# A change to a kernel

A Trainium2 kernel in raw Bass. Each change is traced through the code before it is run; then its result is given, and at the end why.

## The inputs

From the reference program:

~~~python
kernel_name = 'mk_recurrent_d1_jaxref_r4_1ce301'
~~~

The reference program's inputs, by name, type and shape:

~~~text
L0_attn_x: float32 [2, 2048, 256]
L0_attn_W_qkv: float32 [768, 256]
L0_attn_W_proj: float32 [256, 256]
L0_attn_b_proj: float32 [256]
L0_attn_ln_gamma: float32 [256]
L0_attn_ln_beta: float32 [256]
L0_attn_spatial_centers: float32 [256, 2]
L0_ffn_wqkv: float32 [2, 256, 1536]
L0_ffn_q_scale: float32 [2, 64]
L0_ffn_k_scale: float32 [2, 64]
L0_ffn_wo: float32 [2, 512, 256]
L0_ffn_ln_g: float32 [2, 256]
L0_ffn_ln_b: float32 [2, 256]
L0_ffn_w1: float32 [2, 256, 1364]
L0_ffn_b1: float32 [2, 1364]
L0_ffn_w2: float32 [2, 682, 256]
L0_ffn_b2: float32 [2, 256]
~~~

## The kernel

This version passes the check below. Parts that the changes do not touch are left out, as marked.

~~~python
from contextlib import ExitStack
import numpy as np
import concourse.bass as bass
from concourse import mybir
ACT = mybir.ActivationFunctionType
ALU = mybir.AluOpType
AX = mybir.AxisListType
F32 = mybir.dt.float32
F32R = mybir.dt.float32r
BF16 = mybir.dt.bfloat16
I32 = mybir.dt.int32
B, N, D = 2, 2048, 256
NT = N // 128
H, HD = 16, 16
# ... lines 15 to 23 left out
class Line:
    def __init__(self, sem):
        self.new_sem, self.ops, self.sem = sem, [], None
    def phase(self, name):
        self.before = self.last() if self.sem is not None else None
        self.sem, self.n = self.new_sem(name), 0
    def do(self, fn, *waits):
        self.n += 1
        self.ops.append((waits, fn, self.sem, 1))
        return (self.sem, self.n)
    def plain(self, fn):
        self.ops.append(((), fn, None, 0))
    def last(self):
        return (self.sem, self.n) if self.n else self.before
    def hold(self, *waits):
        self.ops.append((waits, None, None, 0))
# ... lines 40 to 43 left out
    def emit(self, eng):
        seen = {}
        for waits, fn, sem, inc in self.ops:
            for w in waits:
                if w is not None and w[1] > seen.get(w[0], 0):
                    seen[w[0]] = w[1]
                    eng.wait_ge(w[0], w[1])
            if sem == "branch":
# ... lines 52 to 54 left out
                before = dict(seen)
            elif sem == "join":
                taken.__exit__(None, None, None)
                seen = before
            elif sem is not None:
                fn(eng).then_inc(sem, inc)
            elif fn is not None:
                fn(eng)
class Queue(Line):
    def __init__(self):
        self.ops, self.landed = [], {}
    def load(self, sem, out, in_, *waits):
        self.landed[sem] = self.landed.get(sem, 0) + 16
        self.ops.append((waits, lambda e: e.dma_start(out, in_), sem, 16))
        return (sem, self.landed[sem])
def build(nc, i, out):
    ctx = ExitStack()
    sb = lambda name, shape, dt=F32, c=ctx: c.enter_context(nc.sbuf_tensor(name, shape, dt))
    sem = lambda name: ctx.enter_context(nc.semaphore(name))
    ps = [ctx.enter_context(nc.psum_tensor(f"ps{n}", [128, 1024], F32)) for n in range(4)]
    def bank(n):
        return ps[n // 2][:, 512 * (n % 2):512 * (n % 2) + 512]
    pe, act, dve, pool = (Line(lambda ph, n=n: sem(f"{n}_{ph}")) for n in ("pe", "act", "dve", "pool"))
    sp = Queue()
# ... lines 79 to 89 stand in the diff
    qk3 = dr("qk3", [2, 3, 256, B * N], BF16)
    mrow = dr("mrow", [3, B, H, N], BF16)
    mrow2 = dr("mrow2", [3, B, H, N], BF16)
    s_d = dr("s_d", [B * N, D])
    dmax_d = dr("dmax_d", [128])
    xs_d = [dr(f"xs{n}", [B, N + 1, 128]) for n in range(2 * DEPTH)]
    R = sb("R", [128, B, NT, D])
    ident = sb("ident", [128, 128])
    zero = sb("zero", [1, 128])
    flag = sb("flag", [1, 1], I32)
# ... lines 100 to 103 left out
    def xs_store(n, b, t, count, wait):
        s = s_xsw[n][b][t // count % 2]
        l = sp.load(s, xs_d[n][b, 1 + 128 * t:1 + 128 * (t + count), :].rearrange("(j p) d -> p j d", p=128),
                    R[:, b, t:t + count, 128:256], wait, (s, sp.landed[s]) if s in sp.landed else None)
# ... lines 108 to 113 left out
    def rsqrt_bits(r, v, tmp, *wait):
        d = dve.do(lambda e: e.tensor_scalar(r.bitcast(I32), v.bitcast(I32), 1, None, op0=ALU.logical_shift_right), *wait)
        d = dve.do(lambda e: e.tensor_scalar(r.bitcast(I32), r.bitcast(I32), -1.0, float(0x5F3759DF), op0=ALU.mult, op1=ALU.add), d)
        for _ in range(3):
            d = pool.do(lambda e: e.tensor_tensor(tmp, r, r, op=ALU.mult), d)
            d = pool.do(lambda e: e.tensor_tensor(tmp, tmp, v, op=ALU.mult), d)
            d = pool.do(lambda e: e.tensor_scalar(tmp, tmp, -0.5, 1.5, op0=ALU.mult, op1=ALU.add), d)
            d = pool.do(lambda e: e.tensor_tensor(r, r, tmp, op=ALU.mult), d)
        return d
    def rsqrt_start(r, v, tmp, wait):
        a = act.do(lambda e: e.activation(tmp, v, ACT.Ln, scale=65536.0), wait)
        return act.do(lambda e: e.activation(r, tmp, ACT.Exp, scale=-0.5, bias=eight[0:r.shape[0], :]), a, eight_set)
    def rsqrt_end(r, v, tmp, a):
        d = dve.do(lambda e: e.scalar_tensor_tensor(tmp, r, -0.5, r, op0=ALU.mult, op1=ALU.mult), a)
        d = dve.do(lambda e: e.tensor_tensor(tmp, tmp, v, op=ALU.mult), d)
        return dve.do(lambda e: e.scalar_tensor_tensor(r, tmp, 1.5, r, op0=ALU.add, op1=ALU.mult), d)
    def split(raw, hi, lo, wait, engine=None):
# ... lines 131 to 133 left out
    phase("A")
# ... lines 135 to 143 left out
    KM = sb("KM", [128, B], F32, cv)
    ccol = sb("ccol", [128, 3, 2], F32, cv)
    dm, dsc, dgt = (sb(name, [128, 1], F32, cv) for name in ("dm", "dsc", "dgt"))
    scratch = lambda at, n: SBs[:, at:at + n, :].rearrange("p a n -> p (a n)")
    NS = [scratch(14, 2), scratch(0, 2)]
    NB = [scratch(at, 1).bitcast(BF16) for at in (13, 2)]
    crow = SBs[:, 3:5, :]
    dx, dy, dt_ = SBs[:, 5:8, :], SBs[:, 8:11, :], SBs[:, 11:14, :]
    dmr = SBs[:, 14, 0:128]
    ca = ExitStack()
    sa = lambda name, shape, dt=F32: sb(name, shape, dt, ca)
    S3 = [sa(f"S3{n}", [128, 3, 512], BF16) for n in range(4)]
    WH = sa("WH", [128, 2, 768], F32R)
    WL = sa("WL", [128, 2, 768], F32R)
    Wraw = sa("Wraw", [128, 2, 768])
    XH = [sa(f"XH{n}", [128, 2, 512], F32R) for n in range(2)]
    XL = [sa(f"XL{n}", [128, 2, 512], F32R) for n in range(2)]
    onesr = sa("onesr", [128, 4, 128])
    onesb = sa("onesb", [128, 4, 128], F32R)
    SQ = [sa(f"SQ{n}", [128, 512], F32R) for n in range(2)]
    RR = [sa(f"RR{n}", [128, 512]) for n in range(3)]
    st = [sa(f"st{n}", [128, 4, 6]) for n in range(2)]
    ve = [sa(f"ve{n}", [128, 4]) for n in range(2)]
    rs = [sa(f"rs{n}", [128, 4]) for n in range(2)]
    tm = [sa(f"tm{n}", [128, 4]) for n in range(2)]
    zb = sa("zb", [16, N], BF16)
    sx = [sem(f"x{c}") for c in range(11)]
    s_w = sem("w")
    s_c = [sem(f"c{n}") for n in range(4)]
    s_s3 = [sem(f"s3{n}") for n in range(4)]
    s_mz = sem("mz")
    s_mr = [sem(f"mr{b}") for b in range(B)]
    s_dm = [sem(f"dm{n}") for n in range(2)]
# ... lines 177 to 184 left out
    lid = sp.load(s_c[0], ident[:, :], i["ident"])
# ... lines 186 to 197 left out
    for b in range(B):
        ns_set = pool.do(lambda e, b=b: e.memset(NS[b], 1.0))
    km_set = pool.do(lambda e: e.memset(KM[:, :], 1.0))
# ... lines 201 to 203 left out
    for b in range(B):
        for s in (1, 2):
            mz = sp.load(s_mz, mrow[s, b], zb[:, :], z2)
    done = {}
    def past(stage, c):
        return done[stage, c] if c >= 0 else None
    uses, freed, held = [], {}, {}
    def next_bank(use):
        uses.append(use)
        n = len(uses) - 1
        return bank(2 + n % 5), freed[uses[n - 5]] if n >= 5 else None
    def w_split(n):
# ... lines 216 to 219 left out
    def ones_round(_):
        done["ones"] = act.do(lambda e: e.activation(onesb[:, :, :], onesr[:, :, :], ACT.Copy), lon)
    def x_stats(c):
        b, t0 = divmod(4 * c, NT)
        p = c % 2
        for j in range(4):
            d = dve.do(lambda e, j=j: e.bn_stats(st[p][:, j, :], R[:, b, t0 + j, :]), xl[c, j], past("x_norm", c - 2))
        for j in range(4):
            a = dve.do(lambda e, j=j: e.bn_aggr(mv[:, 4 * c + j, :], st[p][:, j, :]), d)
        done["x_stats", c] = dve.do(lambda e: e.tensor_scalar(ve[p][:, :], mv[:, 4 * c:4 * c + 4, 1], LN_EPS, None, op0=ALU.add), a)
    def x_rsqrt(c):
        p = c % 2
        done["x_rsqrt", c] = rsqrt_start(rs[p][:, :], ve[p][:, :], tm[p][:, :], done["x_stats", c])
    def x_norm(c):
        b, t0 = divmod(4 * c, NT)
        p = c % 2
        d = rsqrt_end(rs[p][:, :], ve[p][:, :], tm[p][:, :], done["x_rsqrt", c])
        for j in range(4):
            done["x_norm", c, j] = done["x_norm", c] = dve.do(lambda e, j=j: e.tensor_scalar(
                R[:, b, t0 + j, :], R[:, b, t0 + j, :], mv[:, 4 * c + j, 0:1], rs[p][:, j:j + 1],
                op0=ALU.subtract, op1=ALU.mult), d)
        xs_store(0, b, t0, 4, done["x_norm", c])
    def x_t(n):
        c, kf = divmod(n, 2)
        b, t0 = divmod(4 * c, NT)
        for j in range(4):
            w = pe.do(lambda e, j=j: e.transpose(
                bank(kf)[:, 128 * j:128 * j + 128], R[:, b, t0 + j, 128 * kf:128 * kf + 128], ident[:, :]),
                done["x_norm", c, j], lid, past("x_lo", n - 2))
        done["x_t", n] = w
    def x_hi(n):
        c, kf = divmod(n, 2)
        done["x_hi", n] = act.do(lambda e: e.activation(XH[c % 2][:, kf, :], bank(kf), ACT.Copy),
                                 done["x_t", n], past("qk_mm", 4 * c - 5), past("v_mm", 2 * c - 3))
    def x_lo(n):
        c, kf = divmod(n, 2)
        done["x_lo", n] = dve.do(lambda e: e.tensor_tensor(
            XL[c % 2][:, kf, :], bank(kf), XH[c % 2][:, kf, :].bitcast(F32), op=ALU.subtract),
            done["x_hi", n], past("qk_mm", 4 * c - 5), past("v_mm", 2 * c - 3))
    W2 = (WH, WL)
    def three(c, out, part, lhs, rhs, free):
        for n, (w, x, kf) in enumerate(((0, 0, 0), (0, 0, 1), (1, 0, 0), (1, 0, 1), (0, 1, 0), (0, 1, 1))):
            d = pe.do(lambda e, a=lhs(w, x, kf), b=rhs(w, x, kf), n=n: e.matmul(out, a, b, start=(n == 0), stop=(n == 5)),
                      done["x_lo" if x else "x_hi", 2 * c + kf], done["w", part][w], free)
        return d
    def qk_mm(u):
# ... lines 266 to 269 left out
        done["qk_mm", u] = three(c, gb, m // 2, lambda w, x, kf: W2[w][:, kf, 128 * m:128 * m + 128], lambda w, x, kf: X2[x][:, kf, :], free)
    def qk_scale(u):
        return 0.25 if u % 4 < 2 else 1.0
    def qk_sq(u):
        gb = held["qk", u]
        done["qk_sq", u] = act.do(lambda e: e.activation(SQ[u % 2][:, :], gb, ACT.Square, scale=qk_scale(u)),
                                  done["qk_mm", u], past("norm_mm", u - 2))
    def qk_1(u):
        gb = held["qk", u]
        done["qk_1", u] = act.do(lambda e: e.activation(S3[u % 4][:, 0, :], gb, ACT.Copy, scale=qk_scale(u)),
                                 done["qk_mm", u], past("stored", u - 4))
    def qk_rest(u):
        gb = held["qk", u]
        freed["qk", u] = done["qk_rest", u] = dve.do(lambda e: e.scalar_tensor_tensor(
            RR[u % 3][:, :], gb, qk_scale(u), S3[u % 4][:, 0, :], op0=ALU.mult, op1=ALU.subtract),
            done["qk_sq", u], done["qk_1", u], past("qk_3", u - 3))
    def qk_2(u):
        done["qk_2", u] = act.do(lambda e: e.activation(S3[u % 4][:, 1, :], RR[u % 3][:, :], ACT.Copy), done["qk_rest", u])
    def qk_3(u):
        c, m = divmod(u, 4)
        done["qk_3", u] = pool.do(lambda e: e.tensor_tensor(
            S3[u % 4][:, 2, :], RR[u % 3][:, :], S3[u % 4][:, 1, :], op=ALU.subtract), done["qk_2", u], done.get("kones0"))
# ... lines 292 to 294 left out
    def norm_mm(u):
        c, m = divmod(u, 4)
        done["norm_mm", u] = pe.do(lambda e: e.matmul(bank(7), onesb[:, m, :], SQ[u % 2][:, :], start=(m == 0), stop=(m == 3)),
                                   done["qk_sq", u], done["ones"], past("norm_max", c - 1))
    def norm_max(c):
        b, n = divmod(c, 4)
        dve.do(lambda e: e.tensor_scalar(NS[b][32 * n:32 * n + 16, :], bank(7)[0:16, :], 1e-9, 4e9, op0=ALU.max, op1=ALU.min),
               done["norm_mm", 4 * c + 3], ns_set)
        done["norm_max", c] = dve.do(lambda e: e.tensor_reduce(MX[:, c:c + 1], bank(7)[32:48, :], AX.X, ALU.max), done["norm_mm", 4 * c + 3])
    def v_mm(n):
        c, j2 = divmod(n, 2)
        X2 = (XH[c % 2], XL[c % 2])
        gb, free = next_bank(("v", n))
        held["v", n] = gb
        for jj in range(2):
            j = 2 * j2 + jj
            w = three(c, gb[:, 256 * jj:256 * jj + 256], 2, lambda w, x, kf: X2[x][:, kf, 128 * j:128 * j + 128],
                      lambda w, x, kf: W2[w][:, kf, 512:768], free)
        done["v_mm", n] = w
    def v_raw(n):
        c, j2 = divmod(n, 2)
        gb = held["v", n]
# ... lines 317 to 332 stand in the diff
        flat = lambda v: v.rearrange("p a n -> p (a n)")
        def differences(j):
            dve.do(lambda e: e.tensor_scalar(dx[:, j, :], crow[:, 0, :], ccol[:, j, 0:1], None, op0=ALU.subtract), lcr, lcc)
            done["d"] = dve.do(lambda e: e.tensor_scalar(dy[:, j, :], crow[:, 1, :], ccol[:, j, 1:2], None, op0=ALU.subtract))
        def squares():
            d = pool.do(lambda e: e.tensor_tensor(flat(dx), flat(dx), flat(dx), op=ALU.mult), done["d"])
            d = pool.do(lambda e: e.tensor_tensor(flat(dy), flat(dy), flat(dy), op=ALU.mult), d)
            done["d"] = pool.do(lambda e: e.tensor_tensor(flat(dx), flat(dx), flat(dy), op=ALU.add), d)
        def roots():
            d = dve.do(lambda e: e.tensor_scalar(flat(dx), flat(dx), 1e-24, None, op0=ALU.max), done["d"])
            d = rsqrt_bits(flat(dy), flat(dx), flat(dt_), d, done["shift_stored", 0])
            done["d"] = pool.do(lambda e: e.tensor_tensor(flat(dx), flat(dx), flat(dy), op=ALU.mult), d)
# ... lines 345 to 348 left out
        def scale():
            d = dve.do(lambda e: e.tensor_reduce(dm[:, :], dmr, AX.X, ALU.max), done["d"])
            dve.do(lambda e: e.tensor_scalar(dgt[:, :], dm[:, :], 1e-6, -0.1, op0=ALU.is_gt, op1=ALU.mult), d)
            d = dve.do(lambda e: e.tensor_scalar(dsc[:, :], dm[:, :], 1e-6, None, op0=ALU.max), d)
            d = dve.do(lambda e: e.reciprocal(dsc[:, :], dsc[:, :]), d)
            done["d"] = dve.do(lambda e: e.tensor_tensor(dsc[:, :], dsc[:, :], dgt[:, :], op=ALU.mult), d)
        def bias():
            a = act.do(lambda e: e.activation(EB[:, :, :], dx, ACT.Exp, scale=dsc[:, :]), done["d"])
            done["bias"] = dve.do(lambda e: e.memset(EB[0:1, 0, :], 1.0), a)
        return [lambda j=j: differences(j) for j in range(3)] + [squares, roots, greatest, scale, bias]
    def stack_pieces(QS, KS, n, gi, shift, *waits):
        b, g = divmod(gi, 4)
# ... lines 361 to 365 left out
        pieces.append(lambda: sp.load(s_q[n], QS[96:99, :, :], shift[:, b, 4 * g:4 * g + 4, :], *waits))
        return pieces
    def load_stack(*args):
        landed = [piece() for piece in stack_pieces(*args)]
        return landed[-1], landed[-2]
    def first_stack(n):
        if n == 0:
            done["pieces"] = stack_pieces(QS0, KS0, 0, 0, mrow, *[done["stored", u] for u in range(12, 16)], done["shift_stored", 0], mz, done["kones0"])
        l = done["pieces"][n]()
        if n >= 11:
            done["stack", n] = l
    place = ((x_stats, (-1.52,)), (x_rsqrt, (-1.12,)), (x_norm, (-1.03,)), (x_t, (-.41, -.364)), (x_hi, (-.297, -.17)), (x_lo, (-.226, -.097)),
# ... lines 378 to 386 stand in the diff
    for at, stage, n in sorted(todo, key=lambda s: s[0]):
# ... lines 388 to 394 stand in the diff
        KS = (KS0, sm("KS1", [128, 4, N], BF16))
        NP = 6
        P = [sm(f"P{n}", [128, 1024]) for n in range(NP)]
        OC = sm("OC", [128, 2, N])
        SH = sm("SH", [128, 512])
        RC = sm("RC", [128, 512])
        gamB = sm("gamB", [128, D])
        betB = sm("betB", [128, D])
        bpB = sm("bpB", [128, D])
        wp = sm("wp", [128, 2, D])
# ... lines 405 to 407 left out
        lim2 = sm("lim2", [128, 2])
# ... lines 409 to 416 left out
        if not first:
            pool.do(lambda e: e.memset(KS[0][96:128, :, :], 1.0))
        kones = pool.do(lambda e: e.memset(KS[1][96:128, :, :], 1.0))
        loads = {}
        s_free = [None] * 2
        def load_stacks(gi):
            n = gi % 2
            loads[gi] = load_stack(QS[n], KS[n], n, gi, shift, *waits(gi), s_free[n])
        if first:
            loads[0] = first
        else:
            load_stacks(0)
        lm1 = sp.load(s_m, gamB[:, :], i["ln_gamma"].partition_broadcast(128))
        sp.load(s_m, betB[:, :], i["ln_beta"].partition_broadcast(128))
        sp.load(s_m, bpB[:, :], i["b_proj"].partition_broadcast(128))
        sp.load(s_m, half[:, :], i["half"])
# ... lines 433 to 441 stand in the diff
        oc_free = {}
        beside = {}
        def later(k, fn):
            beside.setdefault(k, []).append(fn)
        def base_sums(t):
            b, t = divmod(t, NT)
            d = dve.do(lambda e: e.bn_stats(st2[t % 2][:, :], R[:, b, t, :]))
            base_done["sums"] = dve.do(lambda e: e.bn_aggr(mv2[:, t, :], st2[t % 2][:, :]), d)
        def base_var(_):
# ... lines 451 to 455 left out
        def base(t):
            b, t = divmod(t, NT)
            v = SBs[:, t, :]
            d = dve.do(lambda e: e.tensor_scalar(v, R[:, b, t, :], mv2[:, t, 0:1], rs2[:, t:t + 1], op0=ALU.subtract, op1=ALU.mult),
                       base_done["rsqrt"], stored.get(4 * (b - 1) + t // 4), *base_waits)
            p = pool.do(lambda e: e.tensor_tensor(v, v, gamB[:, :], op=ALU.mult), d, lm)
# ... lines 462 to 464 left out
        def scores(k):
            gi, r = divmod(k, 64)
            c, j = chunks[r // 16], r % 16
            n = gi % 2
            for p in range(2):
                s = slots.pop(0)
                slots.append(s)
                for h in range(2):
                    hh = 2 * p + h
# ... lines 474 to 484 stand in the diff
                    a = dve.do(lambda e, v=v, np_=np_: e.tensor_tensor(
                        v, v, EB[0:np_, j:j + 1, :].to_broadcast([np_, 2, 256]), op=ALU.mult), a)
                exp_done[k, p] = (a, u)
            if r == 63:
                s_free[n] = w
                if gi + 2 < 8:
                    load_stacks(gi + 2)
        def values(k):
            gi, r = divmod(k, 64)
            b, g = divmod(gi, 4)
# ... lines 495 to 498 left out
            for hh in range(4):
# ... lines 500 to 502 left out
                w = pe.do(lambda e, hh=hh, lhs=lhs, u=u: e.matmul(
                    bank(acc)[32 * hh:32 * hh + 32, :], lhs, P[u][:, 512 * (hh % 2):512 * (hh % 2) + 512],
                    start=(j == 0), stop=(j == 15), skip_group_check=True), a, v1, accfree[acc - 6])
# ... lines 506 to 508 left out
        post = {}
        def divide(k, wait):
            gi, r = divmod(k, 64)
            b, g = divmod(gi, 4)
# ... lines 513 to 516 left out
            def sums():
                d = dve.do(lambda e: e.stream_shuffle(SH[:, :], bank(acc), [15 if odd else 16] * 32), wait, post.get("end"))
                post["sums"] = dve.do(lambda e: e.tensor_scalar(SH[:, :], SH[:, :], 1e-30, None, op0=ALU.max), d)
            def least():
                dve.do(lambda e: e.tensor_reduce(lims[:, 0, m:m + 1], SH[:, :], AX.X, ALU.min), post["sums"])
            def greatest():
                post["lims"] = dve.do(lambda e: e.tensor_reduce(lims[:, 1, m:m + 1], SH[:, :], AX.X, ALU.max), post["sums"])
            def ratio():
                post["ratio"] = dve.do(lambda e: e.reciprocal(RC[:, :], SH[:, :]), post["sums"], post.get("end"))
            def scale():
                if not odd:
                    d = dve.do(lambda e: e.scalar_tensor_tensor(o, bank(acc), half[:, 0:1], RC[:, :], op0=ALU.mult, op1=ALU.mult),
                               post["ratio"], lm, oc_free.get(c))
                else:
                    d = dve.do(lambda e: e.scalar_tensor_tensor(SH[:, :], bank(acc), half[:, 1:2], RC[:, :], op0=ALU.mult, op1=ALU.mult),
                               post["ratio"], post["lims"])
                accfree[acc - 6] = post["end"] = d
            def both():
                post["end"] = dve.do(lambda e: e.tensor_tensor(o, o, SH[:, :], op=ALU.add), post["end"])
            k += LAG
            steps = [sums, ratio, least, greatest, scale] + ([both] if odd else [])
            if m < 31:
                for x, fn in zip((2, 3, 5, 6, 7, 8), steps):
                    later(k + x, fn)
# ... lines 541 to 543 left out
                    fn()
            if g == 3:
                for tt in range(4):
                    later(k + tt, lambda tt=tt: project(b, c, tt))
        projected = {}
        def project(b, c, tt):
            if tt == 0:
                projected["slot"] = slots.pop(0)
            s = projected["slot"]
            t = 4 * c + tt
# ... lines 554 to 565 stand in the diff
        base_waits = begin(later) if begin else []
        for b in range(B):
            k0 = 36 + 256 * b + 20 * b
            for t in range(NT):
                later(k0 + t, lambda t=t, b=b: base_sums(NT * b + t))
                later(k0 + 22 + 2 * t, lambda t=t, b=b: base(NT * b + t))
            later(k0 + NT + 1, lambda: base_var(0))
            later(k0 + NT + 2, lambda: base_rsqrt(0))
            later(k0 + NT + 4, lambda: base_rsqrt_end(0))
        if end:
            end(later, lambda: s_free[0])
        for k in range(512 + LAG + 20):
            if k < 512:
                scores(k)
            if LAG <= k < 512 + LAG:
                values(k - LAG)
            for fn in beside.pop(k, ()):
                fn()
# ... lines 584 to 590 stand in the diff
        d = dve.do(lambda e: e.tensor_tensor(flag[:, :], limr[:, 0:1], limr[:, 1:2], op=ALU.mult), d)
        cm.close()
        return written, d
    def maxima():
        cx = ExitStack()
        sx_ = lambda name, shape, dt=F32: sb("X" + name, shape, dt, cx)
        QS = [sx_(f"QS{n}", [128, 4, N], BF16) for n in range(2)]
        KS = [sx_(f"KS{n}", [128, 4, N], BF16) for n in range(2)]
        mx = [sx_(f"mx{n}", [128, 4, NT]) for n in range(2)]
        mx2 = [sx_(f"mx2{n}", [128, 4, NT]) for n in range(2)]
# ... lines 601 to 604 left out
        sfree, mxfree, nmfree, done = [None] * 2, [None] * 2, [None] * 2, []
# ... lines 606 to 608 left out
        for gi in range(8):
            b, g = divmod(gi, 4)
            n = gi % 2
            for dst, part, w in ((QS, QPART, 0), (KS, KPART, 1)):
                for x in range(6):
                    src = qk3[w, part[x], 64 * g:64 * g + 64, b * N:b * N + N].rearrange("(h d) n -> d h n", d=16)
                    l = sp.load(s_q[n], dst[n][16 * x:16 * x + 16, :, :], src, sfree[n])
            for h in range(4):
                for qt in range(NT):
# ... lines 618 to 623 left out
                    for c in range(2):
                        d = dve.do(lambda e, f=f, c=c, h=h, qt=qt, n=n: e.tensor_reduce(
                            (mx if c == 0 else mx2)[n][:, h, qt:qt + 1], ps[2 * f + c][:, :], AX.X, ALU.max), w, mxfree[n])
                    bfree[f] = d
            sfree[n] = w
# ... lines 629 to 631 left out
            pb = ps[2 * f][0:64, 0:128]
            w = pe.do(lambda e, n=n, pb=pb: e.transpose(pb, mx[n][:, :, :].rearrange("p h t -> p (h t)"), ident[:, :]), d, bfree[f])
            mxfree[n] = w
            d = dve.do(lambda e, n=n, pb=pb: e.tensor_scalar(NM[n][:, 0, :], pb, -1.0, None, op0=ALU.mult), w, nmfree[n])
            d = dve.do(lambda e, n=n, pb=pb: e.scalar_tensor_tensor(rr[:, :], pb, -1.0, NM[n][:, 0, :], op0=ALU.mult, op1=ALU.subtract), d, rfree)
# ... lines 637 to 641 left out
        sp.hold(*nmfree)
# ... lines 643 to 654 left out
    def split_piece(raw, hi, lo, wait, first, second):
        a = first.do((lambda e: e.activation(hi, raw, ACT.Copy)) if first is act else (lambda e: e.tensor_copy(hi, raw)), wait)
        return [a, second.do(lambda e: e.tensor_tensor(lo, raw, hi.bitcast(F32), op=ALU.subtract), a)]
    def split_weights(layer, n, first, second=dve):
        if n < 8:
            k, c = n // 4, slice(384 * (n % 4), 384 * (n % 4) + 384)
            weights["split", layer, n] = split_piece(Wraw2[:, k, c], Wh[:, k, c], Wl[:, k, c], weights["w", layer], first, second)
        else:
            weights["split", layer, n] = split_piece(Oraw[:, n - 8, :], Oh[:, n - 8, :], Ol[:, n - 8, :], weights["o", layer], first, second)
    def first_weights(later, freed):
        later(449, lambda: load_weights(0, freed()))
        for n in range(WPIECES):
# ... lines 667 to 682 stand in the diff
        l.branch(flag, flag_set, *after, *s_written)
    phase("X")
    shifts = maxima()
    phase("Y")
    again, _ = attention("Y", mrow2, lambda gi: shifts)
    phase("W")
    again += load_weights(0)
    for n in range(WPIECES):
        split_weights(0, n, dve)
# ... lines 692 to 695 left out
    sp.landed = known
    weights.update(split_before)
    cv.close()
    phase("L")
    exp_and_ln()
    class Area:
        def __init__(self, at, size):
            self.at, self.end = at, at + size
        def new(self, name, shape, dt=F32):
            t = nc.alloc_sbuf_tensor_at(name, shape, dt, offset=self.at)
            self.at += (int(np.prod(shape[1:])) * 4 + 31) // 32 * 32
            assert self.at <= self.end, name
            return t
    KB = 1024
# ... lines 710 to 737 left out
    begin = Area(keep.at, 30 * KB)
    head = Area(begin.at, begin.end - begin.at)
    R2 = [begin.new(f"R2{n}", [128, 128]) for n in range(3)]
    hh = [begin.new(f"hh{n}", [128, 256], F32R) for n in range(2)]
    hl = [begin.new(f"hl{n}", [128, 256], F32R) for n in range(2)]
    sq = [begin.new(f"sq{n}", [128, 16, LD]) for n in range(2)]
    qa = [begin.new(f"qa{n}", [128, LH, 2, 32]) for n in range(2)]
    qb = begin.new("qb", [128, LH, 2, 32])
    kr = [begin.new(f"kr{n}", [128, LH, 2, 32]) for n in range(2)]
    ka = [begin.new(f"ka{n}", [128, LH, 2, 32]) for n in range(2)]
    kb = begin.new("kb", [128, LH, 2, 32])
    vals = Area(begin.end, 12 * KB)
# ... lines 750 to 752 left out
    rest = Area(vals.end, 46 * KB)
# ... lines 754 to 756 left out
    tail = Area(rest.at + 2 * KB, rest.end - rest.at - 2 * KB)
# ... lines 758 to 763 left out
    assert rest.end <= nc.sbuf_usable_end
# ... lines 765 to 804 left out
    def rotate(line, out, src, n, t, *waits):
        for a in range(2):
            d = line.do(lambda e, a=a: e.tensor_tensor(
                out[:, :, a, :], src[:, :, 1 - a, :], table(n, t)[:, a:a + 1, :].to_broadcast([128, LH, 32]), op=ALU.mult), *waits)
# ... lines 809 to 818 left out
    def scale_table(layer, n):
        for m in range(4):
            src = (qsB if m % 2 == 0 else qsS)[:, m // 2:m // 2 + 1, :, :].to_broadcast([128, 4, 2, 32])
            v = tab[:, m, 4 * n:4 * n + 4, :].rearrange("p t (a d) -> p t a d", a=2)
            ready["tab", layer, n] = pool.do(lambda e, v=v, src=src: e.tensor_tensor(v, v, src, op=ALU.mult),
# ... lines 824 to 838 left out
    def attention_layer(layer, T, before, before_kl, before_scores):
        done, freed, held, users = {}, {}, {}, {}
        uses = [0]
        def past(stage, x):
            return done[stage, x] if x >= 0 else None
        def next_bank(use):
            n = 0 if use[0] == "o" and use[1] >= NI - 3 else uses[0] % 3
            uses[0] += 1
            free = freed[users[n]] if n in users else None
# ... lines 848 to 850 left out
        def load_r2(x):
            b, t = tile(x)
            xs = [xs_stored[2 * layer, b, y] for y in (t - 1, t) if y >= 0]
            r2_load[x] = sp.load(s_r2[layer][x % 3], R2[x % 3][:, :], xs_d[2 * layer][b, 128 * t:128 * t + 128, :],
                                 *xs, past("h_t", x - 3), *before())
        def h_t(x):
# ... lines 857 to 859 left out
            pe.do(lambda e: e.transpose(gb[:, 0:128], R[:, b, t, 0:128], ident[:, :]), free, R_done[b, t], *before())
            w = pe.do(lambda e: e.transpose(gb[:, 128:256], R2[x % 3][:, :], ident[:, :]), r2_load[x])
            done["h_t", x] = w
        def h_hi(x):
            gb = held["h", x]
            done["h_hi", x] = act.do(lambda e: e.activation(hh[x % 2][:, :], gb, ACT.Copy), done["h_t", x], past("v_mm", x - 2), *before())
        def h_lo(x):
            gb = held["h", x]
            freed["h", x] = done["h_lo", x] = dve.do(lambda e: e.tensor_tensor(
                hl[x % 2][:, :], gb, hh[x % 2][:, :].bitcast(F32), op=ALU.subtract), done["h_hi", x], past("v_mm", x - 2), *before())
        def project(x, name, part):
# ... lines 871 to 874 left out
            for kf in range(2):
                for y, (l, r) in enumerate(((0, 0), (0, 1), (1, 0))):
                    w = pe.do(lambda e, a=H2[l][:, 128 * kf:128 * kf + 128], c=W2[r][:, kf, 512 * part:512 * part + 512],
                              z=3 * kf + y: e.matmul(gb, a, c, start=(z == 0), stop=(z == 5)),
# ... lines 879 to 890 left out
        def k_sq(x):
            gb = held["k", x]
            freed["k", x] = done["k_sq", x] = act.do(lambda e: e.activation(
# ... lines 894 to 898 left out
        def q_rot(x):
# ... lines 900 to 902 left out
            dve.do(lambda e: e.tensor_tensor(qa[n][:, :, :, :], src, whole(0, t), op=ALU.mult),
                   done["q_sq", x], ready["tab", layer, t // 4], past("q_t", x - 2))
            freed["q", x] = done["q_rot", x] = rotate(dve, qb, src, 1, t, past("q_add", x - 1))
# ... lines 906 to 909 left out
        def v_raw(x):
            b, t = tile(x)
            gb = held["v", x]
            freed["v", x] = done["v_raw", x] = act.do(lambda e: e.activation(
# ... lines 914 to 926 left out
        def n_end(x):
            n = x % 2
            d = done["n_end", x] = rsqrt_end(sr[n][:, :], ss[n][:, :], sn[n][:, :], done["n_start", x])
            done["q_scale", x] = dve.do(lambda e: e.tensor_scalar(nr[x % 4][:, :], sr[n][:, 0:8], -8.0, None, op0=ALU.mult), d)
        def k_scale(x):
            n = x % 2
            k2 = kr[n][:, :, :, :].rearrange("p h a d -> p h (a d)")
            done["k_scale", x] = pool.do(lambda e: e.tensor_tensor(
                k2, k2, sr[n][:, 8:16].unsqueeze(2).to_broadcast([128, LH, LD]), op=ALU.mult), done["n_end", x], done["k_raw", x])
        def k_rot(x):
            b, t = tile(x)
            n = x % 2
            pool.do(lambda e: e.tensor_tensor(ka[n][:, :, :, :], kr[n][:, :, :, :], whole(2, t), op=ALU.mult),
# ... lines 940 to 945 left out
        def heads_t(x, name, src, ready):
            gb, free = next_bank((name, x))
            held[name, x] = gb.rearrange("p (a q) -> p a q", a=4)
            for p in range(4):
                w = pe.do(lambda e, p=p: e.transpose(
                    gb[:, 128 * p:128 * p + 128], src[:, 2 * p:2 * p + 2, :, :].rearrange("p h a d -> p (h a d)"), ident[:, :]),
# ... lines 952 to 960 left out
        def q_lo(x):
            gb = held["qt", x]
            freed["qt", x] = done["q_lo", x] = dve.do(lambda e: e.tensor_tensor(
# ... lines 964 to 968 left out
        def k_lo(x):
            b, t = tile(x)
            gb = held["kt", x]
            freed["kt", x] = done["k_lo", x] = dve.do(lambda e: e.tensor_tensor(
# ... lines 973 to 997 left out
        def exp(z):
            cols = keys(tile(z // 4)[1])[0]
            need_exp()
            for h in range(2):
                a = act.do(lambda e, h=h: e.activation(
                    Pm[z % 3][:, h, cols], Sm[z % 2][:, h, cols], ACT.Exp, bias=nmax[z % 2][:, h:h + 1], scale=-1.0,
                    accum_out=rsum[z % 4][:, h:h + 1]), done["mask_min", z], past("p_t", z - 3))
            done["exp", z] = a
        def p_scale(z):
            cols = keys(tile(z // 4)[1])[0]
            d = dve.do(lambda e: e.reciprocal(rrec[z % 4][:, :], rsum[z % 4][:, :]), done["exp", z])
            for h in range(2):
                d2 = dve.do(lambda e, h=h: e.tensor_scalar(
                    Pm[z % 3][:, h, cols], Pm[z % 3][:, h, cols], rrec[z % 4][:, h:h + 1], None, op0=ALU.mult), d)
            done["p_scale", z] = d2
        def p_t(z):
            k = len(keys(tile(z // 4)[1])[1])
            held["p", z] = pb = bank(5 + z % 2).rearrange("p (h a q) -> p h a q", h=2, a=2)
            for h in range(2):
                for y in range(k):
                    w = pe.do(lambda e, h=h, y=y: e.transpose(
                        pb[:, h, y, :], Pm[z % 3][:, h, 128 * y:128 * y + 128], ident[:, :]), done["p_scale", z], past("p_copy", z - 2))
# ... lines 1020 to 1054 left out
        def o_add(x):
# ... lines 1056 to 1058 left out
            R_done[b, t] = freed["o", x] = done["o_add", x] = d
# ... lines 1060 to 1067 left out
        done["bank"] = lambda n: freed[users[n]]
# ... lines 1069 to 1071 left out
    def ffn_layer(layer, T, attn, before, before_late):
        last = layer == DEPTH - 1
        done = {}
        tiles = [(b, j) for b in range(B) for j in range(2)]
        def past(stage, x):
            return done[stage, x] if x >= 0 else None
        def buf(q):
            return halves[2 * q // NG]
        def waits(q):
            return before() if q < NG // 2 else before_late()
# ... lines 1082 to 1088 left out
        def x_stats(q):
            for y, (b, j) in enumerate(tiles):
                t = 2 * q + j
                dve.do(lambda e, y=y, b=b, t=t: e.bn_stats(bnf[:, y, 0, :], R[:, b, t, 0:128]), R_done[b, t], past("x_norm", q - 1), past("x_norm2", q - 1))
# ... lines 1093 to 1095 left out
            done["x_stats", q] = dve.do(lambda e: e.tensor_scalar(vef[:, :], mvf[:, :, 1], LN_EPS, None, op0=ALU.add), a)
        def x_rsqrt(q):
            done["x_rsqrt", q] = rsqrt_bits(rsf[:, :], vef[:, :], tmf[:, :], done["x_stats", q])
        def normalise(q, line, half, *waits_):
            for y, (b, j) in enumerate(tiles):
                src = buf(q).R2[:, y, :] if half else R[:, b, 2 * q + j, 0:128]
                d = line.do(lambda e, y=y, src=src: e.tensor_scalar(
                    buf(q).hn[:, y, 128 * half:128 * half + 128], src, mvf[:, y, 0:1], rsf[:, y:y + 1], op0=ALU.subtract, op1=ALU.mult),
                    done["x_rsqrt", q], past("x_lo", 2 * q - 1), *waits(q))
            return d
        def x_norm(q):
            done["x_norm", q] = normalise(q, dve, 0)
# ... lines 1108 to 1111 left out
        def x_t(n):
            q, kf = divmod(n, 2)
            for y in range(4):
                w = pe.do(lambda e, y=y: e.transpose(
                    x_bank(n)[:, 128 * y:128 * y + 128], buf(q).hn[:, y, 128 * kf:128 * kf + 128], ident[:, :]),
                    done["x_norm2" if kf else "x_norm", q], past("x_affine", n - 1) if n else attn["bank"](2), attn["o_lo", NI - 1] if n == 2 else None)
            done["x_t", n] = w
        def x_affine(n):
            q, kf = divmod(n, 2)
            done["x_affine", n] = act.do(lambda e: e.activation(
                buf(q).hn[:, :, 128 * kf:128 * kf + 128], x_bank(n).rearrange("p (y q) -> p y q", y=4), ACT.Identity,
                bias=lbc[:, kf:kf + 1], scale=lgc[:, kf:kf + 1]), done["x_t", n], ready["wc", layer])
        def x_hi(n):
            q, kf = divmod(n, 2)
            done["x_hi", n] = act.do(lambda e: e.activation(
                buf(q).hh[:, kf, :].rearrange("p (y q) -> p y q", y=4), buf(q).hn[:, :, 128 * kf:128 * kf + 128], ACT.Copy),
                done["x_affine", n], past("gate_mm", HT * q - 1))
        def x_lo(n):
            q, kf = divmod(n, 2)
            done["x_lo", n] = dve.do(lambda e: e.tensor_tensor(
                buf(q).hl[:, kf, :].rearrange("p (y q) -> p y q", y=4), buf(q).hn[:, :, 128 * kf:128 * kf + 128],
                buf(q).hh[:, kf, :].bitcast(F32).rearrange("p (y q) -> p y q", y=4), op=ALU.subtract),
                done["x_hi", n], past("gate_mm", HT * q - 1))
        freed, users, uses, held = {}, {}, [0], {}
        def hidden(v, name, mt):
            q, m = divmod(v, HT)
            n = uses[0] % 2
            uses[0] += 1
            free = freed[users[n]] if n in users else attn["mask_min", 4 * NI - 1]
# ... lines 1141 to 1144 left out
            for kf in range(2):
                for y, (l, r) in enumerate(((0, 0), (0, 1), (1, 0))):
                    w = pe.do(lambda e, a=W2[l][:, kf, mt, :], c=H2[r][:, kf, :], z=3 * kf + y: e.matmul(
                        gb, a, c, start=(z == 0), stop=(z == 5)), done["x_hi", 2 * q + kf], done["x_lo", 2 * q + kf], *split, free)
# ... lines 1149 to 1154 left out
        def gelu(v):
# ... lines 1156 to 1162 left out
            if m < HT - 1:
                freed["gate", v] = done["gelu", v]
        def product(v):
# ... lines 1166 to 1170 left out
            d = dve.do(lambda e: e.scalar_tensor_tensor(
                buf(q).U[p, :], gb[p, :], b1c[p, c:c + 1], buf(q).G[p, :], op0=ALU.add, op1=ALU.mult), w, done["gelu", v], past("u_lo", v - 1))
            freed["value" if m < HT - 1 else "gate", v] = done["product", v] = d
# ... lines 1174 to 1179 left out
        def u_free(v):
            q, m = divmod(v, HT)
            if m == HT - 1:
                return past("second", v - HT)
            n = 5 * q + m - 2
            return past("second", HT * (n // 5) + n % 5)
# ... lines 1186 to 1199 left out
        def second(v):
# ... lines 1201 to 1215 left out
            done["second", v] = w
        def add(q):
            for b in range(B):
                v = R[:, b, 2 * q:2 * q + 2, :]
                d = dve.do(lambda e, b=b, v=v: e.tensor_tensor(
                    v, v, bank(5 + b).rearrange("p (j d) -> p j d", j=2), op=ALU.add), done["second", HT * q + HT - 1])
# ... lines 1222 to 1225 left out
        def load_out(q):
            for b in range(B):
                waits = (past("plus_x", 2 * (q - 1) + b), *before_late())
                done["sx", q, b] = sp.load(s_sx[b], sxx[b][:, :, :], tokens(i["x"], b, 2 * q, 2), *waits)
                done["ss", q, b] = sp.load(s_ss[b], sss[b][:, :, :], tokens(s_d, b, 2 * q, 2), *waits, *s_written)
        def tanh(n):
            q, b = divmod(n, 2)
            table_of[0] = "gelu"
            done["tanh", n] = act.do(lambda e: e.activation(sg[b][:, :, :], R[:, b, 2 * q:2 * q + 2, :], ACT.Tanh, scale=0.5),
                                     done["add", q, b], past("out", n - 2), *before_late())
        def silu(n):
            q, b = divmod(n, 2)
            v = sg[b][:, :, :]
            done["silu", n] = dve.do(lambda e: e.scalar_tensor_tensor(
                v, v, 1.0, R[:, b, 2 * q:2 * q + 2, :], op0=ALU.add, op1=ALU.mult), done["tanh", n])
        def times_s(n):
            q, b = divmod(n, 2)
            v = sg[b][:, :, :]
            done["times_s", n] = pool.do(lambda e: e.tensor_tensor(v, v, sss[b][:, :, :], op=ALU.mult), done["silu", n], done["ss", q, b])
        def plus_x(n):
            q, b = divmod(n, 2)
            v = sg[b][:, :, :]
            d = done["plus_x", n] = dve.do(lambda e: e.scalar_tensor_tensor(
                v, v, 0.5, sxx[b][:, :, :], op0=ALU.mult, op1=ALU.add), done["times_s", n], done["sx", q, b])
            done["out", n] = sp.load(s_out[b], out[b, 256 * q:256 * q + 256, :].rearrange("(j p) d -> p j d", p=128), v, d)
        place = ((load_r2, (-21,)), (x_stats, (-15.67,)), (x_rsqrt, (-13.17,)), (x_norm, (-11.22,)), (x_norm2, (-11.21,)), (x_t, (-7.41, -5.67)), (x_affine, (-6.77, -3.07)),
                 (x_hi, (-2.42, -1.94)), (x_lo, (-1.74, -1.14)), (gate_mm, (0, 3.48, 6.08, 7.38, 13.9, 18.69)), (value_mm, (1.3, 4.78, 8.68, 12.6, 15.64, 18.7)),
                 (gelu, (1.5, 4.98, 7.58, 11.19, 16.32, 21.15)), (product, (3.46, 6.28, 10.18, 14.65, 18.21, 22.07)),
                 (u_hi, (4.32, 8.06, 11.67, 16.8, 19.07, 22.93)), (u_lo, (5.42, 9.24, 12.35, 17.47, 19.74, 23.61)),
                 (second, (9.98, 11.29, 17.38, 19.99, 21.3, 25.21)), (add, (26.73,)))
        if last:
            place = ((load_r2, (-32.5,)), (x_stats, (-29.42,)), (x_rsqrt, (-14.51,)), (x_norm, (-11.81,)), (x_norm2, (-11.8,)), (x_t, (-7.41, -5.66)), (x_affine, (-6.77, -5.02)),
                     (x_hi, (-2.38, -1.9)), (x_lo, (-1.58, -.98)), (gate_mm, (0, 3.48, 6.08, 8.68, 13.9, 18.69)), (value_mm, (1.3, 4.78, 7.38, 12.6, 17.39, 18.7)),
                     (gelu, (1.5, 4.98, 7.62, 13.04, 16.32, 21.18)), (product, (3.46, 6.28, 11.7, 15.14, 18.89, 22.23)),
                     (u_hi, (4.32, 7.14, 12.56, 16.8, 19.75, 23.09)), (u_lo, (5.42, 8.26, 14.41, 18.1, 20.43, 23.77)),
                     (second, (9.98, 11.29, 15.64, 19.99, 21.3, 25.21)), (add, (26.73,)), (load_out, (18,)), (tanh, (28.23, 28.75)),
                     (silu, (29.55, 30.21)), (times_s, (31.47, 32.13)), (plus_x, (32.79, 33.5)))
        first = {load_r2: -21, x_stats: -15.67, x_rsqrt: -12.99}
        todo = [(T + FTIME * q + (first.get(stage, at[n]) if q == 0 else at[n]), lambda stage=stage, x=len(at) * q + n: stage(x))
# ... lines 1265 to 1270 left out
    for layer in range(DEPTH):
        TF = T + 32.4 * LTIME
        ffn_done = gates.get(("f", layer - 1))
        after = lambda name, layer=layer: (lambda: gates[name, layer])
# ... lines 1275 to 1277 left out
        else:
            attn, stages = attention_layer(layer, T, after("early", layer - 1), after("late_x", layer - 1), after("end", layer - 1))
# ... lines 1280 to 1282 left out
        todo += [(t, lambda name=name, gate=gate: gate(name)) for name, t in (
            ("weights", T + LTIME * (NI - 1 - 1.1)), ("heads", T + LTIME * (NI - 1 - .42)), ("attn", T + LTIME * (NI - 1 + 2.34)),
            ("early", TF + FTIME * (NG / 2 + 1.2)), ("late_x", TF + FTIME * (NG - 1) - 1.1), ("end", TF + FTIME * NG + 5))]
        t = T + LTIME * 5
        todo.append((t, lambda layer=layer: load_ffn_weights(layer, *(gates["end", layer - 1] if layer else ()))))
        todo += [(t + LTIME * (1.5 + n), lambda n=n, layer=layer: split_ffn_weights(layer, n)) for n in range(14)]
        if layer + 1 < DEPTH:
            todo.append((TF, lambda layer=layer: [l.phase(f"L{layer + 1}") for l in lines]))
# ... lines 1291 to 1308 left out
    phase("Z")
    sp.hold(*[(s, v) for s, v in sp.landed.items()])
# ... lines 1311 to 1316 left out
def constants():
# ... lines 1318 to 1331 left out
    scale = np.power(base[None, :], power[:, None]).astype(f)
    cos, sin = np.cos(freqs).astype(f), np.sin(freqs).astype(f)
    twice = lambda first, second: np.concatenate([first, second], axis=1)
    rot = np.stack([twice(cos * scale, cos * scale), twice(-sin * scale, sin * scale),
                    twice(cos / scale, cos / scale), twice(-sin / scale, sin / scale)]).astype(f)
    rot = rot.reshape(4, NT, 128, LD).transpose(2, 0, 1, 3)
    a, j = np.arange(128)[:, None], np.arange(128)[None, :]
    before, own = np.where(j >= a, 0.0, -1e30), np.where(j <= a, 0.0, -1e30)
    mask = np.concatenate([before, own, before], axis=1).astype(f)
    return {"ident": np.eye(128, dtype=f), "ones": ones, "half": half, "rot": np.ascontiguousarray(rot), "mask": mask}
# ... lines 1342 to 1381 left out
~~~

## The check

Each version is built for the chip and then run in the instruction-level simulator with its race detector on. The run must end, and the outputs must be finite and agree with the reference within bounds. A version can fail by a data race, a semaphore race, a deadlock, NaN or inf, wrong values, a read of memory that it has not written, or a refusal by the build. The simulator fills memory that was never written with NaN and refuses most reads of bytes that still belong to an earlier tile.

## Change 1, to the kernel above

~~~diff
--- before.py
+++ after.py
@@ -79,11 +79,12 @@
     lines = (pe, act, dve, pool)
     s_xsw = [[[sem(f"xsw{n}{b}{r}") for r in range(2)] for b in range(B)] for n in range(2 * DEPTH)]
     s_xs0 = sem("xs0")
-    def phase(name, landed=None):
+    def phase(name, landed=None, waiting=None):
         before = [l.last() for l in lines] if pe.sem is not None else []
         before += sp.landed.items() if landed is None else landed
         for l in lines:
-            l.hold(*before)
+            if waiting is None or l in waiting:
+                l.hold(*before)
             l.phase(name)
         sp.hold(*before)
     dr = lambda name, shape, dt=F32: nc.dram_tensor(name, shape, dt).ap()
@@ -317,16 +318,18 @@
         vt = V[:, 4 * c + 2 * j2:4 * c + 2 * j2 + 2, :, 0:16]
         freed["v", n] = done["v_raw", n] = act.do(lambda e: e.activation(
             vt, gb.rearrange("p (t h d) -> p t h d", t=2, h=H), ACT.Copy), done["v_mm", n])
-    def shift(b):
+    def shift_scale(b):
         km = KM[:, b:b + 1]
         for n in range(4):
             d = dve.do(lambda e, n=n: e.tensor_reduce(KM[32 * n:32 * n + 16, b:b + 1], MX[:, 4 * b:4 * b + 4], AX.X, ALU.max),
                        done["norm_max", 4 * b + 3], km_set)
         d = dve.do(lambda e: e.tensor_scalar(km, km, 1e-9, 4e9, op0=ALU.max, op1=ALU.min), d)
-        d = dve.do(lambda e: e.tensor_scalar(km, km, 1.05, None, op0=ALU.mult), d)
-        a = act.do(lambda e: e.activation(NS[b], NS[b], ACT.Ln, scale=km), d)
-        a = act.do(lambda e: e.activation(NS[b], NS[b], ACT.Exp, scale=0.5), a)
-        d = done["shift", b] = dve.do(lambda e: e.tensor_scalar(NB[b], NS[b], -1.0, None, op0=ALU.mult), a)
+        done["shift_scale", b] = dve.do(lambda e: e.tensor_scalar(km, km, 1.05, None, op0=ALU.mult), d)
+    def shift_root(b):
+        a = act.do(lambda e: e.activation(NS[b], NS[b], ACT.Ln, scale=KM[:, b:b + 1]), done["shift_scale", b])
+        done["shift_root", b] = act.do(lambda e: e.activation(NS[b], NS[b], ACT.Exp, scale=0.5), a)
+    def shift(b):
+        d = dve.do(lambda e: e.tensor_scalar(NB[b], NS[b], -1.0, None, op0=ALU.mult), done["shift_root", b])
         for n in range(4):
             done["shift_stored", b] = sp.load(s_mr[b], mrow[0, b, :, 512 * n:512 * n + 512], NB[b][32 * n:32 * n + 16, :], d)
     def bias_stages():
@@ -378,9 +381,9 @@
              (qk_mm, (0, .136, .272, .431)), (qk_sq, (.157, .343, .497, .652)), (qk_1, (.207, .293, .448, .601)),
              (qk_rest, (.285, .414, .689, .837)), (qk_2, (.393, .547, .776, .927)), (qk_3, (.469, .622, .851, 1.002)),
              (norm_mm, (.408, .567, .818, .977)), (v_mm, (.682, .841)), (v_raw, (.998, 1.048)), (norm_max, (1.22,)))
-    once = [(w_split, -.5 + .01 * n, n) for n in range(2)] + [(w_split, .2, 2), (ones_round, .1, 0), (shift, 4.3, 0)]
+    once = [(w_split, -.5 + .01 * n, n) for n in range(2)] + [(w_split, .2, 2), (ones_round, .1, 0), (shift_scale, 4.3, 0), (shift_root, 4.46, 0), (shift, 4.62, 0)]
     once += [(ones_of_stack, 2.5 + .5 * n, n) for n in range(4)] + [(first_stack, 5.3 + .12 * n, n) for n in range(13)]
-    second = {x_stats: -.06, x_rsqrt: .3, x_norm: .34}
+    second = {x_stats: -.06, x_rsqrt: .15, x_norm: .2}
     todo = [(second.get(stage, c + at[n]) if c == 1 else c + at[n], stage, len(at) * c + n)
             for stage, at in place for c in range(8) for n in range(len(at))]
     todo += [(at, stage, n) for stage, at, n in once]
@@ -388,7 +391,7 @@
         stage(n)
     qk_written = [done["stored", u] for u in range(28, 32)]
     ca.close()
-    def attention(tag, shift, waits, first=None, begin=None, end=None):
+    def attention(tag, shift, waits, first=None, begin=None, end=None, banks=None):
         cm = ExitStack()
         sm = lambda name, shape, dt=F32: sb(tag + name, shape, dt, cm)
         QS = (QS0, sm("QS1", [128, 4, N], BF16))
@@ -433,9 +436,9 @@
         lm = sp.load(s_m, wp[:, :, :], i["wproj"].rearrange("k p d -> p k d"))
         load_stacks(1)
         pb = pool.do(lambda e: e.tensor_tensor(betB[:, :], betB[:, :], bpB[:, :], op=ALU.add), lm, kones)
-        sfree = [None] * 3
+        sfree = [(banks[2 * n], banks[2 * n + 1]) if banks else () for n in range(3)]
         pfree = [None] * NP
-        accfree = [None, None]
+        accfree = [banks[6], banks[7]] if banks else [None, None]
         slots, unit = [0, 1, 2], [0]
         base_done = {}
         stored = {}
@@ -474,11 +477,11 @@
                     w = pe.do(lambda e, s=s, h=h, hh=hh: e.matmul(
                         ps[s][:, 512 * h:512 * h + 512], KS[n][0:99, hh, 128 * j:128 * j + 128],
                         QS[n][0:99, hh, 512 * c:512 * c + 512], start=True, stop=True),
-                        *loads[gi], kones if n or not first else None, sfree[s])
+                        *loads[gi], kones if n or not first else None, *sfree[s])
                 u = unit[0] % NP
                 unit[0] += 1
                 a = act.do(lambda e, s=s, u=u: e.activation(P[u][:, :], ps[s][:, :], ACT.Exp), w, pfree[u])
-                sfree[s] = a
+                sfree[s] = (a,)
                 if c == 0 and j < 3:
                     np_ = 128 if j < 2 else 1
                     v = P[u][0:np_, :].rearrange("p (h q) -> p h q", h=2)[:, :, 1:257]
@@ -554,12 +557,12 @@
             for kf in range(2):
                 w = pe.do(lambda e, kf=kf: e.matmul(
                     ps[s][:, 256 * tt:256 * tt + 256], OC[:, kf, 128 * t:128 * t + 128], wp[:, kf, :],
-                    start=(kf == 0), stop=(kf == 1)), post["end"], lm, sfree[s])
+                    start=(kf == 0), stop=(kf == 1)), post["end"], lm, *sfree[s])
             if tt == 3:
                 v = SBs[:, 4 * c:4 * c + 4, :]
                 d = dve.do(lambda e: e.tensor_tensor(v, ps[s][:, :].rearrange("p (t d) -> p t d", t=4), v, op=ALU.add),
                            w, *[base_done[b, 4 * c + x] for x in range(4)])
-                sfree[s] = d
+                sfree[s] = (d,)
                 oc_free[c] = w
                 slots.append(s)
                 stored[4 * b + c] = sp.load(s_so[c], tokens(s_d, b, 4 * c, 4), v, d)
@@ -584,7 +587,7 @@
         written = [(s_so[n], sp.landed[s_so[n]]) for n in range(4)]
         for lim, op in ((0, ALU.min), (1, ALU.max)):
             d = dve.do(lambda e, lim=lim, op=op: e.tensor_reduce(lim2[:, lim:lim + 1], lims[:, lim, :], AX.X, op), dve.last())
-            w = pe.do(lambda e, lim=lim: e.transpose(ps[0][0:1, 512 * lim:512 * lim + 128], lim2[:, lim:lim + 1], ident[:, :]), d, *sfree)
+            w = pe.do(lambda e, lim=lim: e.transpose(ps[0][0:1, 512 * lim:512 * lim + 128], lim2[:, lim:lim + 1], ident[:, :]), d, *sfree[0], *sfree[1], *sfree[2])
             d = dve.do(lambda e, lim=lim, op=op: e.tensor_reduce(limr[:, lim:lim + 1], ps[0][0:1, 512 * lim:512 * lim + 128], AX.X, op), w)
         d = dve.do(lambda e: e.tensor_scalar(limr[:, 0:1], limr[:, 0:1], 1e-18, None, op0=ALU.is_gt), d)
         d = dve.do(lambda e: e.tensor_scalar(limr[:, 1:2], limr[:, 1:2], 1e18, None, op0=ALU.is_lt), d)
@@ -667,16 +670,19 @@
             later(466 + 3 * n, lambda n=n: split_weights(0, n, dve))
     def last_of_a(later):
         waits = []
-        later(4, lambda: shift(1))
+        later(1, lambda: shift_scale(1))
+        later(3, lambda: shift_root(1))
+        later(5, lambda: shift(1))
         stages = bias_stages()
         for n, fn in enumerate(stages):
             later((8, 9, 10, 12, 16, 36, 42, 44)[n], fn)
         later(45, lambda: waits.extend((done["shift_stored", 1], done["bias"])))
         return waits
-    phase("M", ())
-    pool.hold(*qk_written)
-    sp.hold(*qk_written)
-    s_written, flag_set = attention("M", mrow, lambda gi: (*qk_written, done["shift_stored", gi // 4], mz), (done["stack", 12], done["stack", 11]), last_of_a, first_weights)
+    banks = [past("x_lo", 14), past("x_lo", 15)] + [None] * 5 + [past("norm_max", 7)]
+    for n in range(len(uses) - 5, len(uses)):
+        banks[2 + n % 5] = freed[uses[n]]
+    phase("M", qk_written, (pool,))
+    s_written, flag_set = attention("M", mrow, lambda gi: (*qk_written, done["shift_stored", gi // 4], mz), (done["stack", 12], done["stack", 11]), last_of_a, first_weights, banks)
     after = [(l.sem, l.n) for l in lines]
     known, split_before = dict(sp.landed), dict(weights)
     for l in (*lines, sp):
~~~

### Trace

1. The diff, in its order.
   - `phase` gains `waiting`: only the listed lines hold on `before`. `sp.hold(*before)` stays.
   - `shift` is split into `shift_scale` (DVE: KM), `shift_root` (ACT: NS) and `shift` (DVE: NB, then the store to mrow).
   - `once` places the three parts at 4.3, 4.46 and 4.62. `second` moves x_rsqrt and x_norm of tile 1 to .15 and .2.
   - `attention` gains `banks`. `sfree` entries become tuples and `accfree` starts from banks[6] and banks[7].
   - Score matmuls, `project` and the final transposes unpack `sfree`.
   - `last_of_a` runs the three shift parts at k = 1, 3, 5.
   - Phase M: `banks` is built, then `phase("M", qk_written, (pool,))` replaces a hold of all four engines.

2. The split shift. `shift_root(1)` waits on `done["shift_scale", b]`, a DVE count taken after the last KM write. `shift` waits on `done["shift_root", b]`, and the four stores wait on `d`. In the build order scale precedes root, which precedes shift, both at 4.3/4.46/4.62 and at k = 1/3/5. `shift_scale(1)` waits for `norm_max` 7. For b = 0 the last needed maximum is placed at 3 + 1.22 = 4.22, before 4.3. `roots` reads `done["shift_stored", 0]`, set at 4.62. The chain is intact.

3. The move for tile 1. x_stats stands at -.06, x_rsqrt at .15, x_norm at .2, and x_t at 1 - .41 = .59. Every producer key exists before its reader, and the waits themselves are unchanged.

4. The PSUM handover. There are 32 qk uses and 16 v uses, so `uses` has 48 entries and n runs over 43..47. In tile 7 the order is qk28..31 (7.0, 7.136, 7.272, 7.431), then v14, v15 (7.682, 7.841), so the last five are qk29, qk30, qk31, v14, v15.
   - 43 % 5 = 3 gives bank 5 qk_rest(29). 44 gives bank 6 qk_rest(30). 45 gives bank 2 qk_rest(31). 46 and 47 give banks 3 and 4 v_raw(14) and v_raw(15).
   - Banks 0 and 1 take x_lo 14 and 15, the last readers of `bank(kf)`. Bank 7 takes `norm_max` 7, after the NS read on the same DVE line.
   - Slots 0, 1, 2 start with pairs (0,1), (2,3), (4,5), and the accumulators with 6 and 7. Every PSUM bank has its last reader awaited, and the tuple form is used at each printed reader.

5. What the removed hold also did. `ca.close()` returns the phase A SBUF, and `sm(...)` hands it out again. The old `phase("M", ())` made PE, ACT and DVE wait for the last operation of every engine. Do the new waits also cover the SBUF reuse? Bytes per partition from the start of `ca`:
   - S3: 4 × 3072, 0..12288. WH, WL, Wraw: 6144 each, to 30720. XH: 30720..38912. XL: 38912..47104. onesr to 49152, onesb to 51200. SQ0 and SQ1 to 55296. RR0: 55296..57344. RR1 and RR2 to 61440.
   - In `attention`: QS1 0..16384, KS1 16384..32768, then P0..P5 of 4096 bytes each: P0 at 32768, P4 at 49152, P5 at 53248..57344. OC runs from 57344 to 73728.
   This assumes that the freed stack is handed out again in order, which is what the contexts express.

6. QS1 and KS1. They are filled by SP loads behind `sp.hold(*before)`, which includes all four engines and qk_written. The memset `kones` is on Pool, which keeps its hold. These close.

7. P0 to P4. The first exp writes P0 after the first score pair. That pair waits for x_lo 14 and 15, and DVE's earlier reads of XH precede those. PE's earlier reads of XH and XL precede the pair, as matmuls complete in program order by the Trainium skill's TensorE page. P4 covers onesb and SQ0, read by PE in `norm_mm`, earlier on PE's stream. None of these regions has a Pool reader in the printed lines.

8. P5 covers SQ1 and RR0. RR0 serves u % 3 == 0, last u = 30. Its users are `qk_rest(30)` on DVE (write), `qk_2(30)` on ACT (read) and `qk_3(30)` on Pool: `S3[u % 4][:, 2, :], RR[u % 3][:, :], S3[u % 4][:, 1, :]`. Who orders Pool's read before ACT's first write of P5?
   - Units: k = 0 gives P0, P1; k = 1 gives P2, P3; k = 2 gives P4, P5. The P5 write is `activation(P[u][:, :], ps[s][:, :], ACT.Exp), w, pfree[u]` with `pfree[5]` None, so only `w` counts.
   - `w` waits on `*loads[gi]`, `kones if n or not first else None`, and `*sfree[s]`. For gi = 0, n = 0 and `first` is set, so kones is None.
   - `loads[0]` is the first stack. It waits on stored 12..15, shift_stored 0, mz and kones0. Its last piece stands at 6.74, before qk_3(30) at 7.851, so SP's queue order does not help.
   - The sfree values for k = 2, p = 1 (slot 2) are the previous exp on that slot. Initial slots bring x_lo 14/15, qk_rest 29/31 and v_raw 14/15.

9. Does any of those carry qk_3(30) indirectly? `qk_rest(u)` waits `past("qk_3", u - 3)`, so qk_rest(31) brings qk_3(28). `qk_1(31)` waits stored(27), which brings qk_3(27) at most. `qk_2(31)` waits qk_rest(31). v_raw(15) waits v_mm(15) only. On Pool's line qk_3(28) precedes 29 and 30, so it proves nothing about 30.
   The consumers of qk_3(30) are the store of u = 30 and qk_written. These now reach only Pool and SP through the new phase call. Neither ACT nor PE waits on Pool or on qk_written before k = 2: `shift_scale(1)` at k = 1 is DVE work that ACT does not await by then, and the Pool bias work starts at k = 12. So the ACT write of P5 and the Pool read of RR0 have no ordering between them.

10. Remaining places. OC covers RR1, RR2, the small st, ve, rs and tm buffers, and zb. Its DVE writer waits for `lm`, an SP load issued after `sp.hold(*before)`, so Pool's qk_3(31) and qk_3(29) are covered. The final transposes unpack all three tuples, so they are legal. No wait cycle appears, since the change removes waits and adds only waits on earlier phase A work. The second attention passes no `banks` and gets empty tuples behind a full barrier.

11. Weighing. PSUM is fully handed over, and the shift split is sound. SBUF is not: the first exp into P[5] overwrites RR[0] while nothing orders it after Pool's `qk_3(30)`. In time Pool may well finish earlier, so values could come out right, but the missing order stands on any schedule and the race detector would be expected to report it. The residual doubt is the exact placement by the allocator.

Verdict before the run: it fails with a data race (chance of passing: 24 in 100).

### Result

The version failed with a data race.

~~~text
RaceCondition: Single-core race (core 0)
WRITE(MP5) without proper synchronization with prior op READ(RR0) which is Pool instruction #46, but this WRITE is only synchronized with Pool instructions through #44.
Prior Instruction I-40038 :  PL TensorTensor wait:S[act_A]>=147 out=[dt.bfloat16@S32_set+1024:[[1536, 128], [1, 512]]] in=[dt.float32@RR0_set:[[512, 128], [1, 512]], dt.bfloat16@S32_set+512:[[1536, 128], [1, 512]]] op=AluOpType.subtract  update:S[pool_A]++1
Current Instruction I-24251 : ACT Activation wait:S[pe_M]>=12 out=[dt.float32@MP5_set:[[1024, 128], [1, 1024]]] in=[dt.float32@ps2_set:[[1024, 128], [1, 1024]], 0, 1, 0] func=ActivationFunctionType.Exp  update:S[act_M]++1
~~~

## Trying a fix

Steps 8 and 9 found this fault: `MP5` is P5, written by ACT's first exp there after `pe_M` >= 12, and Pool instruction #46 is `qk_3(30)` reading `RR0`, with Pool known only through #44. `pfree[5]` starts as None, so the missing Pool wait belongs there.

~~~diff
--- before.py
+++ after.py
@@ -438,5 +438,5 @@
         pb = pool.do(lambda e: e.tensor_tensor(betB[:, :], betB[:, :], bpB[:, :], op=ALU.add), lm, kones)
         sfree = [(banks[2 * n], banks[2 * n + 1]) if banks else () for n in range(3)]
-        pfree = [None] * NP
+        pfree = [None] * (NP - 1) + [banks[8] if banks else None]
         accfree = [banks[6], banks[7]] if banks else [None, None]
         slots, unit = [0, 1, 2], [0]
@@ -679,5 +679,5 @@
         later(45, lambda: waits.extend((done["shift_stored", 1], done["bias"])))
         return waits
-    banks = [past("x_lo", 14), past("x_lo", 15)] + [None] * 5 + [past("norm_max", 7)]
+    banks = [past("x_lo", 14), past("x_lo", 15)] + [None] * 5 + [past("norm_max", 7), past("qk_3", 31)]
     for n in range(len(uses) - 5, len(uses)):
         banks[2 + n % 5] = freed[uses[n]]
~~~

The first exp into P5 now waits for Pool's `qk_3(31)`, which follows `qk_3(30)` on Pool's line, so every phase A read of an RR tile is over. No cycle arises: that Pool work needs only earlier phase A work. The other engines keep their early start, and the second attention pass still gets None. The remaining risk is another early write over freed bytes in left-out lines, which the first report could have hidden. Chance of passing: 83 in 100.

The patched version passed the check.

The run confirms that the sixth exp's new wait closes the reported pair and that no further fault shows in the check; the patched version was not run on a chip. The patch cures the fault. It waits for `qk_3(31)`, one Pool operation later than RR0 needs, since RR1 lies under OC. Lines of `attention` that are left out could also write freed bytes early; for those only the check speaks.

## Why change 1 failed

The rule comes from the code: bytes freed by `ca.close()` and handed out again by `sm(...)` need the first write ordered after the last read and the last write of those bytes on every engine that used them. Before the change, `phase("M", ())` gave that order by holding every engine on the last work of all four.

A chip can be harmed: the Trainium skill's overview calls unsynced concurrent access to the same memory a real hazard. Five exps go ahead of the write, so a visible error may be rare (not run).

The trace in hindsight. The forecast was right. Steps 8 and 9 decided it, and they hold. The result settles the doubt about the allocator's placement at the reported place, since MP5 does meet RR0. Steps 5 to 8 rested on the freed space being handed out again in order. Step 9 leaned in part on `stored` and Step 4 on the bank request in `qk_mm`, both left out. The patched version passed, so no second fault was hidden behind the first in this check.

To carry over. When an all-engine hold at a phase boundary is narrowed, lay the freed SBUF under the new buffers in bytes and find, for each first write, a wait, direct or through other waits, that covers the last read and the last write of those bytes on every engine that used them, the writing engine included.
